# A change to a kernel

A Trainium2 kernel in raw Bass. Each change is traced through the code before it is run; then its result is given, and at the end why.

## The inputs

From the reference program:

~~~python
kernel_name = 'mk_conv_preact_d1_conv_nhwc16_r2_6c1e6b'
_drawn_inputs = setup_inputs
def setup_inputs(seed: int=0):
    np.random.seed(seed)
    _w = jnp.asarray
    def _rec_inputs():
        import jax
        import jax.numpy as jnp
        _gk = jax.random.key(seed)
        x = -0.0002928 + 1 * jax.random.normal(jax.random.fold_in(_gk, 1), (8, 256, 32, 16), jnp.float32)
        return x
    x = _rec_inputs()
    def _L0_conv_setup():
        import jax, jax.numpy as jnp
        import numpy as np
        B, S, C_IN, M = (8, 256, 32, 16)
        C_OUT, N_HEADS = (32, 8)
        C_H = C_OUT * N_HEADS
        def _mv_linear(x, W, b):
            return jnp.einsum('oc,bscm->bsom', W, x) + b[None, None, :, None]
        key = jax.random.key(seed)
        ks = jax.random.split(key, 9)
        scale = 0.02
        return {'x': jax.random.normal(ks[0], (B, S, C_IN, M), dtype=jnp.float32), 'Wq': jax.random.normal(ks[1], (C_H, C_IN), dtype=jnp.float32) * scale, 'bq': jnp.zeros((C_H,), dtype=jnp.float32), 'Wk': jax.random.normal(ks[2], (C_H, C_IN), dtype=jnp.float32) * scale, 'bk': jnp.zeros((C_H,), dtype=jnp.float32), 'Wv': jax.random.normal(ks[3], (C_H, C_IN), dtype=jnp.float32) * scale, 'bv': jnp.zeros((C_H,), dtype=jnp.float32), 'Wo': jax.random.normal(ks[4], (C_OUT, C_H), dtype=jnp.float32) * scale, 'bo': jnp.zeros((C_OUT,), dtype=jnp.float32)}
    _L0_conv_all = _L0_conv_setup()
    _L0_conv_in = {k: v for k, v in _L0_conv_all.items() if k in ('Wq', 'bq', 'Wk', 'bk', 'Wv', 'bv', 'Wo', 'bo')}
    del _L0_conv_all
    return {'x': x, 'L0_conv_Wq': _L0_conv_in['Wq'], 'L0_conv_bq': _L0_conv_in['bq'], 'L0_conv_Wk': _L0_conv_in['Wk'], 'L0_conv_bk': _L0_conv_in['bk'], 'L0_conv_Wv': _L0_conv_in['Wv'], 'L0_conv_bv': _L0_conv_in['bv'], 'L0_conv_Wo': _L0_conv_in['Wo'], 'L0_conv_bo': _L0_conv_in['bo']}
def setup_inputs(seed=0):
    import zlib
    import numpy as np
    out = dict(_drawn_inputs(seed))
    spreads = {'L0_conv_bq': (0.0, 0.388),
     'L0_conv_bk': (0.0, 0.338),
     'L0_conv_bv': (0.0, 0.1),
     'L0_conv_bo': (0.0, 0.1)}
    factors = {'L0_conv_Wq': 8.0, 'L0_conv_Wk': 3.111}
    for name, (base, spread) in spreads.items():
        noise = np.random.default_rng([zlib.crc32(name.encode()), seed]).standard_normal(out[name].shape)
        drawn = base * np.exp(spread * noise) if base else spread * noise
        out[name] = jnp.asarray(drawn.astype(out[name].dtype))
    for name, factor in factors.items():
        out[name] = (out[name] * factor).astype(out[name].dtype)
    return out
~~~

## The kernel

This version passes the check below. Parts that the changes do not touch are left out, as marked.

~~~python
import numpy as np
from contextlib import ExitStack
import concourse.bass as bass
from concourse import mybir
B, S, C, M = 8, 256, 32, 16
CH = 256
G = 8
P = 128
Q = P // C
T = M // Q
SC = S // P
HC = CH // P
PER_GROUP = S * C * (M // G)
EPS = 1e-5
NP = 3
ST = NP * (C + 1)
DIAG = 0
SAME = DIAG + C
MEAN = SAME + P
PICK = MEAN + 2 * P
ONES = PICK + M
LOMASK = ONES + C
OWN = LOMASK + 1
PAIR = OWN + Q
BLO = PAIR + 2
TLO = BLO + 1
PICKT = TLO + 1
NCONST = PICKT + T
ANCHOR = {1: 1, 2: 12, 3: 24, 4: 37, **{j: M * (j - 2) + 3 for j in range(5, B)}}
CHAIN = dict(
    sum_rows=-19, mean=-16, gram=-11, variance=-6, t01_product=0, tb_product=3, t23_product=4,
    sum_groups=-18, read_mean=-15, read_gram=-9, sum_diagonal=-8, read_variance=-5,
    read_t0=1, read_t1=2, read_tb=4, read_t2=5, read_t3=6,
)
NEVER = -1000
HI_FIRST, SPLIT_WQ = 5, 8
EARLY = {
    1: {**CHAIN, **dict(sum_rows=NEVER, mean=NEVER, gram=NEVER, sum_groups=NEVER, read_mean=NEVER, read_gram=NEVER,
                        sum_diagonal=NEVER, variance=-1, read_variance=-1, t23_product=1, tb_product=1,
                        read_t0=0, read_t1=1, read_tb=1, read_t2=2, read_t3=3)},
    2: {**CHAIN, **dict(sum_rows=-11, mean=-9, gram=-7, variance=-4, sum_groups=-11, read_mean=-9,
                        read_gram=-6, sum_diagonal=-5, read_variance=-4)},
    3: {**CHAIN, **dict(sum_rows=-14, mean=-12, gram=-10, sum_groups=-13, read_mean=-11)},
    4: {**CHAIN, **dict(sum_rows=-17, mean=-14, sum_groups=-16, read_mean=-13)},
    5: {**CHAIN, **dict(sum_rows=-18, sum_groups=-17)},
}
OUT = dict(read_acc=3, a_columns=4, read_a=6, weights=12, read_weights=14,
           y01_product=11, read_y01=12, y23_product=15)
OUT_LAST = dict(read_acc=3, a_columns=4, read_a=5, weights=8, read_weights=10,
                y01_product=1, read_y01=3, y23_product=2, read_y23=4,
                y01_second=12, read_y01_second=13, y23_second=13, read_y23_second=14)
def due(step, slot):
    for j, anchor in ANCHOR.items():
        if slot == anchor + EARLY.get(j, CHAIN)[step]:
            return j
    return None
def shape_constants():
# ... lines 58 to 61 left out
    for hf in range(2):
        rows = (p // C) % 2 == hf
        k[rows, MEAN + hf * P:MEAN + (hf + 1) * P] = -1.0 / (PER_GROUP * C)
    for m in range(M):
        k[C * (m % Q) + m // Q, PICK + m] = 1.0
# ... lines 67 to 78 left out
def build(nc, x_rows, x_cols, wq_stack, wq_rep, bq_rep, wk_rep, bk_rep, wv, wo, bv, bo_rep, consts, y_cols):
    f32 = mybir.dt.float32
    f32r = mybir.dt.float32r
    ALU = mybir.AluOpType
    ACT = mybir.ActivationFunctionType
    AX = mybir.AxisListType
    NS = 4
    NE = 2 * Q
    LEAD = 2
    AHEAD = 3
    ctx = ExitStack()
    with ctx:
        def sb(name, shape, dt=f32):
            return ctx.enter_context(nc.sbuf_tensor(name, shape, dt))
        def bank(name):
            return ctx.enter_context(nc.psum_tensor(name, [P, 512], f32))
        def sem(name):
            return ctx.enter_context(nc.semaphore(name))
# ... lines 97 to 105 left out
        bq_rows = sb("bq_rows", [P, T, CH], f32r)
        bk_sb = sb("bk_sb", [P, CH])
        wv_sb = sb("wv_sb", [P, HC, C])
        wo_sb = sb("wo_sb", [P, HC, C])
# ... lines 110 to 116 left out
        xc = sb("xc", [P, SC, M, C + 1])
        xcT = sb("xcT", [P, 2, T, S])
        part = sb("part", [P, G // 2])
        nm = sb("nm", [P, G])
        nm_own = sb("nm_own", [P, T, 2])
        nmT = sb("nmT", [P, B, T])
        gram = sb("gram", [P, T, C + 1])
        gdiag = sb("gdiag", [P, T, C])
        trace = sb("trace", [P, T])
        vare = sb("vare", [P, T])
        rs2 = sb("rs2", [P, T])
        rs = sb("rs", [P, B, T])
        gnorm = sb("gnorm", [P, T, C])
        ssum = sb("ssum", [P, T])
        sblk = sb("sblk", [P, 2, Q, T])
        sblk_first = sb("sblk_first", [P, Q, C // T, T])
        tb_rows = sb("tb_rows", [P, CH])
        tb_hi = sb("tb_hi", [P, CH], f32r)
        tb_st = sb("tb_st", [P, CH], f32r)
        t_sb = sb("t_sb", [P, 2, T + 1, CH])
        t_parts = sb("t_parts", [P, 2, 2, T + 1, CH], f32r)
        stack = sb("stack", [ST, 2, Q, T, CH], f32r)
        negmax = sb("negmax", [P, NS, HC])
        rowsum = sb("rowsum", [P, NE // Q, Q, HC])
        e_sb = sb("e_sb", [P, NE, HC, CH])
        recip = sb("recip", [P, T, Q, HC, C])
# ... lines 143 to 149 left out
        s_bank = [bank(f"s_bank{i}") for i in range(NS)]
        acc = bank("acc")
        bx = bank("bx")
        by = bank("by")
        bz = bank("bz")
        k_loaded = sem("k_loaded")
        bq_loaded = sem("bq_loaded")
# ... lines 157 to 178 left out
        vare_done = sem("vare_done")
# ... lines 180 to 182 left out
        ssum_done = sem("ssum_done")
        sblk_done = sem("sblk_done")
        t01_mm = sem("t01_mm")
        t23_mm = sem("t23_mm")
        tb_mm = sem("tb_mm")
        t_read = sem("t_read")
# ... lines 189 to 212 left out
        def after(eng, s, count):
            if count > 0:
                eng.wait_ge(s, count)
        def rows_of(eng, j):
            eng.wait_ge(xs_loaded[j], 16)
            return xs[:, j]
        def stat_bank(j):
            return acc if j == 1 else bx
        def t23_bank(j):
            return {0: bx}.get(j, bz)
        def y23_bank(j):
            return bx if j >= B - 3 else bz
# ... lines 225 to 232 left out
        def _(sp):
            def load_rows(j):
                sp.dma_start(xs[:, j], x_rows[j]).then_inc(xs_loaded[j], 16)
            def load_cols(j):
                sp.dma_start(xT[:, j], x_cols[j]).then_inc(xT_loaded[j], 16)
            def stack_up(j):
# ... lines 239 to 241 left out
                def high(q):
                    part = t_parts[C * q:C * q + C, side, 0, None, 0:T, :].to_broadcast([C, 2, T, CH])
                    sp.dma_start(stack[0:2 * C, side, q, :, :].bitcast(f32), part.bitcast(f32)
                                 ).then_inc(stacked[side][q], 16)
                def low(q):
                    sp.dma_start(stack[2 * C:3 * C, side, q, :, :].bitcast(f32),
                                 t_parts[C * q:C * q + C, side, 1, 0:T, :].bitcast(f32)).then_inc(stacked[side][q], 16)
                def bias(part):
                    dst = stack[NP * C:NP * C + 2, side] if part == 0 else stack[NP * C + 2:ST, side]
                    src = t_parts[0:2 * M, side, 0, T, :] if part == 0 else t_parts[0:M, side, 1, T, :]
                    sp.dma_start(dst.bitcast(f32), src.bitcast(f32)).then_inc(bias_stacked[side], 16)
                for q in range(Q):
                    high(q)
# ... lines 255 to 259 left out
            def store(j):
                sp.wait_ge(y01_read, j + 1)
                sp.wait_ge(y23_read, j + 1)
                sp.dma_start(y_cols[j], yb[:, j % 2]).then_inc(y_stored[j % 2], 16)
# ... lines 264 to 285 left out
        def _(pe):
            def sum_rows(j):
                src = rows_of(pe, j)
                dst = stat_bank(j)
                if j == 2:
                    pe.wait_ge(t_read, T)
                if j >= 3:
                    pe.wait_ge(vare_done, j)
                for ch in range(SC):
                    for hf in range(2):
                        k = 2 * ch + hf
                        mm = nc.tensor.matmul(dst[C * k:C * k + C, 0:CH], ones_m,
                                              src[:, ch, 8 * hf:8 * hf + 8, :].rearrange("p m c -> p (m c)"),
                                              start=True, stop=True)
                mm.then_inc(part_mm, 1)
            def mean(j):
                pe.wait_ge(part_done, j + 1)
                dst = stat_bank(j)
                for hf in range(2):
                    mm = nc.tensor.matmul(dst[:, 4 * hf:4 * hf + 4], k_sb[:, MEAN + P * hf:MEAN + P * hf + P],
                                          part[:, :], start=True, stop=True)
                mm.then_inc(mean_mm, 1)
            def gram_of(j):
                pe.wait_ge(mean_done, j + 1)
                pe.wait_ge(centred, j + 1)
                if j < 2:
                    pe.wait_ge(centred_by_dve, j + 1)
                if j == 0:
                    pe.wait_ge(set_zeros, 1)
                dst = stat_bank(j)
                for t in range(T):
                    for ch in range(SC):
                        for q in range(Q):
                            mm = nc.tensor.matmul(dst[C * q:C * q + C, (C + 1) * t:(C + 1) * (t + 1)],
                                                  xc[:, ch, Q * t + q, 0:C], xc[:, ch, Q * t + q, :],
                                                  start=(ch == 0), stop=(ch == SC - 1))
                mm.then_inc(gram_mm, 1)
            def variance(j):
                pe.wait_ge(gram_done, j + 1)
                pe.wait_ge(trace_done, j + 1)
                nc.tensor.matmul(stat_bank(j)[:, 0:T], same_m, trace[:, :], start=True, stop=True).then_inc(var_mm, 1)
            def t_product(j, first, done, dst):
                pe.wait_ge(gnorm_done, j + 1)
                if dst is acc:
                    pe.wait_ge(vare_done, 2)
                if first == 0:
                    after(pe, t_read, T * j)
                    after(pe, y23_read, j - 4)
                elif dst is bz:
                    pe.wait_ge(t_read, T * j + 2)
                for i in range(2):
                    for q in range(Q):
                        rows = slice(C * q, C * q + C)
                        mm = nc.tensor.matmul(dst[rows, CH * i:CH * i + CH], gnorm[rows, first + i, :],
                                              wk_sb[rows, :], start=True, stop=True)
                mm.then_inc(done, 1)
            def tb_product(j):
                pe.wait_ge(sblk_done, j + 1)
                after(pe, tb_done, j)
                after(pe, a_done, j - 2)
                nc.tensor.matmul(by[0:2 * M, 0:CH], sblk[:, :, :, :].rearrange("p k q t -> p (k q t)"), wk_sb[:, :],
                                 start=True, stop=True).then_inc(tb_mm, 1)
            def tb_product_first():
                pe.wait_ge(sblk_done, 1)
                nc.tensor.matmul(by[:, 0:CH], sblk_first[:, :, :, :].rearrange("p q k t -> p (q k t)"), wk_sb[:, :],
                                 start=True, stop=True).then_inc(tb_mm, 1)
            def score_first(halves):
                for p, h in halves:
                    t, q = p // Q, p % Q
                    pe.wait_ge(t_read, t + 1)
                    after(pe, exped, p - NS + 1)
                    rows = slice(C * q, C * q + C)
                    nc.tensor.matmul(s_bank[p % NS][:, CH * h:CH * h + CH], wq_sb[rows, P * h:P * h + P],
                                     t_sb[rows, 0, t, :], start=True, stop=False)
                for p, h in halves:
                    t, q = p // Q, p % Q
                    rows = slice(C * q, C * q + NP * T)
                    mm = nc.tensor.matmul(s_bank[p % NS][:, CH * h:CH * h + CH], bq_rows[rows, t, P * h:P * h + P],
                                          tb_st[rows, :], start=False, stop=True)
                    if h == HC - 1:
                        mm.then_inc(scores, 1)
            def score(b, p):
                if b == 0:
                    score_first([(p, 1), (p + 1, 0)] if p + 1 < M else [(p, 1)])
                    return
                side = b % 2
                pe.wait_ge(stacked[side][p % Q], 32 * ((b + 1) // 2))
                pe.wait_ge(bias_stacked[side], 32 * ((b + 1) // 2))
                if b == 1 and p == 0:
                    pe.wait_ge(set_dve, 2)
                n = M * b + p
                after(pe, exped, n - NS + 1)
                for h in range(HC):
                    mm = nc.tensor.matmul(s_bank[p % NS][:, CH * h:CH * h + CH], wq_st[:, P * h:P * h + P],
                                          stack[:, side, p % Q, p // Q, :], start=True, stop=True)
                mm.then_inc(scores, 1)
            def column_sums(b, t, h):
                if h == 0:
                    pe.wait_ge(inverted, T * b + t + 1)
                    if t == 0:
                        after(pe, acc_read, b)
                    if b == 0 and t == 0:
                        pe.wait_ge(t_read, 2 * T)
                for q in range(Q):
                    mm = nc.tensor.matmul(acc[C * q:C * q + C, 0:CH], recip[:, t, q, h, :],
                                          e_sb[:, (Q * t + q) % NE, h, :],
                                          start=(t == 0 and h == 0), stop=(t == T - 1 and h == HC - 1))
                if h == HC - 1:
                    mm.then_inc(summed, 1)
            def a_columns(j):
                if j == 0:
                    pe.wait_ge(set_pool, 1)
                pe.wait_ge(acc_read, j + 1)
                pe.wait_ge(tb_done, min(j + 3, B))
                after(pe, beff_done, j)
                for h in range(HC):
                    mm = nc.tensor.matmul(by[:, M * h:M * h + M], a_sb[:, P * h:P * h + P], pick_m,
                                          start=True, stop=True)
                mm.then_inc(a_mm, 1)
            def weights(j):
                pe.wait_ge(ws_done, j + 1)
                pe.wait_ge(a_done, j + 1)
                pe.wait_ge(tb_done, min(j + 4, B))
                for h in range(HC):
                    for q in range(Q):
                        nc.tensor.matmul(by[C * q:C * q + C, 0:T * C], wv_sb[:, h, :], ws[:, h, :, q, :],
                                         start=(h == 0), stop=(h == HC - 1))
                for h in range(HC):
                    for q in range(Q):
                        a_q = aT[:, h, :].rearrange("p (t q) -> p t q", q=Q)[:, :, q]
                        mm = nc.tensor.matmul(by[C * q:C * q + C, P:P + T], wobv[:, h, :], a_q,
                                              start=(h == 0), stop=(h == HC - 1))
                mm.then_inc(w_mm, 1)
            def y_product(j, first, done):
                pe.wait_ge(wf_done, j + 1)
                pe.wait_ge(xcT_done, j + 1)
                dst = bz if first == 0 else y23_bank(j)
                pe.wait_ge(t_read, T * (min(j + 5, B) if j < B - 3 else B))
                after(pe, y01_read, j)
                after(pe, y23_read, j)
                if first == 2 and dst is bz:
                    pe.wait_ge(y01_read, j + 1)
                if dst is bx:
                    pe.wait_ge(vare_done, B)
                for i in range(2):
                    for q in range(Q):
                        rows = slice(C * q, C * q + C)
                        mm = nc.tensor.matmul(dst[rows, S * i:S * i + S], wf[rows, j % 2, first + i, :],
                                              xcT[rows, j % 2, first + i, :], start=True, stop=True)
                mm.then_inc(done, 1)
            def element(b):
                last = b == B - 1
                at = OUT_LAST if last else OUT
                for p in range(M):
                    slot = M * b + p
                    if p + AHEAD < M:
                        score(b, p + AHEAD)
                    elif not last:
                        score(b + 1, p + AHEAD - M)
                    if (j := due("sum_rows", slot)) is not None:
                        sum_rows(j)
                    if slot >= Q + 1 and p % Q in (1, 2):
                        n = (slot - Q - 1) // Q
                        column_sums(n // T, n % T, p % Q - 1)
                    if b >= 1 and p == at["a_columns"]:
                        a_columns(b - 1)
                    if (j := due("mean", slot)) is not None:
                        mean(j)
                    if (j := due("t01_product", slot)) is not None:
                        t_product(j, 0, t01_mm, bz)
                    if (j := due("tb_product", slot)) is not None:
                        tb_product(j)
                    if (j := due("t23_product", slot)) is not None:
                        t_product(j, 2, t23_mm, bz)
                    if (j := due("gram", slot)) is not None:
                        gram_of(j)
                    if b >= 1 and p == at["weights"]:
                        weights(b - 1)
                    if b >= 2 and p == at["y01_product"]:
                        y_product(b - 2, 0, y01_mm)
                    if (j := due("variance", slot)) is not None:
                        variance(j)
                    if b >= 2 and p == at["y23_product"]:
                        y_product(b - 2, 2, y23_mm)
                    if last and p == at["y01_second"]:
                        y_product(b - 1, 0, y01_mm)
                    if last and p == at["y23_second"]:
                        y_product(b - 1, 2, y23_mm)
            pe.wait_ge(k_loaded, 16)
            sum_rows(0)
            mean(0)
            sum_rows(1)
            gram_of(0)
            mean(1)
            variance(0)
            pe.wait_ge(w_loaded, 16 * 8)
            t_product(0, 0, t01_mm, bz)
            tb_product_first()
            t_product(0, 2, t23_mm, t23_bank(0))
            pe.wait_ge(bq_done, 1)
            pe.wait_ge(tb_split, 2)
            score_first([(0, 0)])
            score(0, 0)
            gram_of(1)
            for p in range(1, AHEAD):
                score(0, p)
            for b in range(B):
                element(b)
            for h in range(HC):
                column_sums(B - 1, T - 1, h)
            a_columns(B - 1)
            weights(B - 1)
            y_product(B - 1, 0, y01_mm)
            y_product(B - 1, 2, y23_mm)
        @block.vector
        def _(dve):
            def sum_groups(j):
                dve.wait_ge(part_mm, j + 1)
                after(dve, mean_mm, j)
                nc.vector.tensor_reduce(part[:, :], stat_bank(j)[:, 0:CH].rearrange("p (g e) -> p g e", g=G // 2),
                                        op=ALU.add, axis=AX.X).then_inc(part_done, 1)
            def read_mean(j):
                dve.wait_ge(mean_mm, j + 1)
                after(dve, centred, j)
                after(dve, nm_own_done, j)
                nc.vector.tensor_copy(nm[:, :], stat_bank(j)[:, 0:G]).then_inc(mean_done, 1)
            def read_gram(j):
                dve.wait_ge(gram_mm, j + 1)
                after(dve, sblk_done, j)
                nc.vector.tensor_copy(gram[:, :, :].rearrange("p t c -> p (t c)"),
                                      stat_bank(j)[:, 0:T * (C + 1)]).then_inc(gram_done, 1)
            def sum_diagonal(j):
                dve.wait_ge(diag_done, j + 1)
                nc.vector.tensor_reduce(trace[:, :], gdiag[:, :, :], op=ALU.add, axis=AX.X).then_inc(trace_done, 1)
            def read_variance(j):
                dve.wait_ge(var_mm, j + 1)
                after(dve, rs_done, j)
                nc.vector.tensor_scalar(vare[:, :], stat_bank(j)[:, 0:T], EPS, None, ALU.add).then_inc(vare_done, 1)
            def read_t(j, t):
                dve.wait_ge(t01_mm if t < 2 else t23_mm, j + 1)
                dve.wait_ge(ssum_done, j + 1)
                after(dve, parts_done, j - 2)
                if j == 2:
                    dve.wait_ge(scores, M)
                src = bz if t < 2 else t23_bank(j)
                mm = nc.vector.scalar_tensor_tensor(t_sb[:, j % 2, t, :], bk_sb[:, :], ssum[:, t:t + 1],
                                                    src[:, CH * (t % 2):CH * (t % 2) + CH], ALU.mult, ALU.add)
                mm.then_inc(t_read, 1)
            def read_tb(j):
                dve.wait_ge(tb_mm, j + 1)
                after(dve, parts_done, j - 2)
                nc.vector.scalar_tensor_tensor(t_sb[0:2 * M, j % 2, T, :], bk_sb[0:2 * M, :], rows_all[0:2 * M, :],
                                               by[0:2 * M, 0:CH], ALU.mult, ALU.add).then_inc(tb_done, 1)
            def high_part(j):
                dve.wait_ge(t_read, T * (j + 1))
                dve.wait_ge(tb_done, j + 1)
                nc.vector.tensor_copy(t_parts[:, j % 2, 0].rearrange("p t n -> p (t n)"),
                                      t_sb[:, j % 2].rearrange("p t n -> p (t n)")).then_inc(hi_done, 1)
            def maximum(b, p):
                dve.wait_ge(scores, M * b + p + 1)
                nc.vector.tensor_reduce(negmax[:, p % NS, :],
                                        s_bank[p % NS][:, :].rearrange("p (h n) -> p h n", h=HC),
                                        op=ALU.max, axis=AX.X, negate=True).then_inc(maxed, 1)
            def invert(b, t):
                dve.wait_ge(exped, M * b + Q * (t + 1))
                nc.vector.reciprocal(recip[:, t, :, :, t], rowsum[:, t % 2, :, :]).then_inc(inverted, 1)
            def read_acc(j):
                dve.wait_ge(summed, T * (j + 1))
                after(dve, a_mm, j)
                nc.vector.tensor_copy(a_sb[:, :], acc[:, 0:CH]).then_inc(acc_read, 1)
            def read_a(j):
                dve.wait_ge(a_mm, j + 1)
                after(dve, w_mm, j)
                nc.vector.tensor_copy(aT[:, :, :].rearrange("p h m -> p (h m)"),
                                      by[:, 0:HC * M]).then_inc(a_done, 1)
            def read_weights(j):
                dve.wait_ge(w_mm, j + 1)
                dve.wait_ge(rs_done, j + 1)
                after(dve, wf_done, j)
                nc.vector.tensor_tensor(wn[:, :, :], by[:, 0:T * C].rearrange("p (t c) -> p t c", t=T),
                                        rs[:, j, :, None].to_broadcast([P, T, C]), ALU.mult).then_inc(wn_done, 1)
            def read_bias(j):
                dve.wait_ge(w_mm, j + 1)
                dve.wait_ge(mean_cols_done, j + 1)
                after(dve, y01_read, j - 1)
                after(dve, y23_read, j - 1)
                nc.vector.scalar_tensor_tensor(beff[:, j % 2, :], by[:, P:P + T], bo_sb[:, :], nmT[:, j, :],
                                               ALU.add, ALU.subtract).then_inc(beff_done, 1)
            def read_y23(j):
                dve.wait_ge(y23_mm, j + 1)
                dve.wait_ge(beff_done, j + 1)
                after(dve, y_stored[j % 2], 16 * (j // 2))
                nc.vector.tensor_tensor(yb[:, j % 2, 2:4, :],
                                        y23_bank(j)[:, :].rearrange("p (i s) -> p i s", i=2),
                                        beff[:, j % 2, 2:4, None].to_broadcast([P, 2, S]), ALU.add
                                        ).then_inc(y23_read, 1)
            def element(b):
                last = b == B - 1
                at = OUT_LAST if last else OUT
                for p in range(M):
                    slot = M * b + p
                    if p + LEAD < M:
                        maximum(b, p + LEAD)
                    elif not last:
                        maximum(b + 1, p + LEAD - M)
                    if slot >= Q + 1 and p % Q == 1:
                        n = (slot - Q - 1) // Q
                        invert(n // T, n % T)
                    if slot == HI_FIRST:
                        high_part(1)
                    if slot == SPLIT_WQ:
                        split_wq()
                    if b >= 3 and p == 0:
                        read_y23(b - 3)
                    if (j := due("sum_groups", slot)) is not None:
                        sum_groups(j)
                    if b >= 1 and p == at["read_acc"]:
                        read_acc(b - 1)
                    if (j := due("read_t0", slot)) is not None:
                        read_t(j, 0)
                    if (j := due("read_mean", slot)) is not None:
                        read_mean(j)
                    if (j := due("read_t1", slot)) is not None:
                        read_t(j, 1)
                    if b >= 1 and p == at["read_a"]:
                        read_a(b - 1)
                    if (j := due("read_tb", slot)) is not None:
                        read_tb(j)
                    if (j := due("read_t2", slot)) is not None:
                        read_t(j, 2)
                    if (j := due("read_t3", slot)) is not None:
                        read_t(j, 3)
                    if (j := due("read_gram", slot)) is not None:
                        read_gram(j)
                    if (j := due("sum_diagonal", slot)) is not None:
                        sum_diagonal(j)
                    if (j := due("read_variance", slot)) is not None:
                        read_variance(j)
                    if b >= 1 and p == at["read_weights"]:
                        read_weights(b - 1)
                        read_bias(b - 1)
                    if last and p == at["read_y23"]:
                        read_y23(b - 2)
                    if last and p == at["read_y23_second"]:
                        read_y23(b - 1)
            def centre_chunk(j):
                dve.wait_ge(mean_done, j + 1)
                after(dve, gram_mm, j)
                shift = nm[:, :, None, None].to_broadcast([P, G, M // G, C])
                nc.vector.tensor_tensor(xc[:, 0, :, 0:C].rearrange("p (g k) c -> p g k c", g=G),
                                        rows_of(dve, j)[:, 0].rearrange("p (g k) c -> p g k c", g=G), shift, ALU.add
                                        ).then_inc(centred_by_dve, 1)
            def split_wq():
                dve.wait_ge(w_loaded, 16 * 8)
                nc.vector.tensor_copy(wq_hi[:, :], wq_raw[:, :]).then_inc(set_dve, 1)
                dve.wait_ge(set_dve, 1)
                nc.vector.scalar_tensor_tensor(wq_st[:, :], wq_hi[:, :].bitcast(f32),
                                               k_sb[0:ST, LOMASK:LOMASK + 1], wq_raw[:, :], ALU.mult, ALU.add
                                               ).then_inc(set_dve, 1)
            def split_bq():
                dve.wait_ge(bq_loaded, 16)
                nc.vector.tensor_copy(bq_hi[:, :], bq_sb[:, :]).then_inc(bq_split, 1)
                dve.wait_ge(bq_split, 1)
                nc.vector.scalar_tensor_tensor(bq_st[:, :], bq_hi[:, :].bitcast(f32), k_sb[:, BLO:BLO + 1], bq_sb[:, :],
                                               ALU.mult, ALU.add).then_inc(bq_split, 1)
            def diagonal_first():
                dve.wait_ge(gram_mm, 1)
                nc.vector.tensor_tensor(gdiag[:, :, :], bx[:, 0:T * (C + 1)].rearrange("p (t c) -> p t c", t=T)[:, :, 0:C],
                                        diag_m[:, None, :].to_broadcast([P, T, C]), ALU.mult
                                        ).then_inc(diag_done, 1)
            def scaled_first():
                dve.wait_ge(vare_done, 1)
                nc.vector.reciprocal(rs2[:, :], vare[:, :]).then_inc(rs2_done, 1)
                dve.wait_ge(rs2_done, 1)
                nc.vector.tensor_tensor(gnorm[:, :, :], gram[:, :, 0:C], rs2[:, :, None].to_broadcast([P, T, C]),
                                        ALU.mult).then_inc(gnorm_done, 1)
            def read_tb_first():
                dve.wait_ge(tb_mm, 1)
                nc.vector.scalar_tensor_tensor(tb_rows[:, :], bk_sb[:, :], rows_all[:, :], by[:, 0:CH],
                                               ALU.mult, ALU.add).then_inc(tb_done, 1)
                dve.wait_ge(tb_done, 1)
                nc.vector.tensor_copy(tb_hi[:, :], tb_rows[:, :]).then_inc(tb_split, 1)
                dve.wait_ge(tb_split, 1)
                nc.vector.scalar_tensor_tensor(tb_st[:, :], tb_hi[:, :].bitcast(f32), k_sb[:, TLO:TLO + 1], tb_rows[:, :],
                                               ALU.mult, ALU.add).then_inc(tb_split, 1)
            dve.wait_ge(k_loaded, 16)
            sum_groups(0)
            split_bq()
            read_mean(0)
            centre_chunk(0)
            sum_groups(1)
            diagonal_first()
            read_gram(0)
            sum_diagonal(0)
            read_mean(1)
            read_variance(0)
            scaled_first()
            centre_chunk(1)
            dve.wait_ge(w_loaded, 16 * 8)
            dve.wait_ge(set_zeros, 2)
            read_t(0, 0)
            read_tb_first()
            read_t(0, 1)
            read_t(0, 2)
            read_t(0, 3)
            maximum(0, 0)
            read_gram(1)
            sum_diagonal(1)
            maximum(0, 1)
            for b in range(B):
                element(b)
            def scale_wo_last(j):
                dve.wait_ge(a_done, j + 1)
                dve.wait_ge(w_mm, j)
                nc.vector.tensor_tensor(ws[:, :, :, :, :].rearrange("p h t q c -> p h (t q) c"),
                                        wo_sb[:, :, None, :].to_broadcast([P, HC, M, C]),
                                        aT[:, :, :, None].to_broadcast([P, HC, M, C]), ALU.mult
                                        ).then_inc(ws_done, 1)
            def add_identity_last(j):
                dve.wait_ge(wn_done, j + 1)
                nc.vector.tensor_tensor(wf[:, j % 2], wn[:, :, :], diag_m[:, None, :].to_broadcast([P, T, C]),
                                        ALU.add).then_inc(wf_done, 1)
            invert(B - 1, T - 1)
# ... lines 709 to 716 left out
        def _(act):
            def exponentials(b, p):
                n = M * b + p
                act.wait_ge(maxed, n + 1)
                if p % Q == 0:
                    after(act, summed, T * b + p // Q - 1)
                for h in range(HC):
                    last = nc.scalar.activation(e_sb[:, p % NE, h, :], s_bank[p % NS][:, CH * h:CH * h + CH],
                                                ACT.Exp, bias=negmax[:, p % NS, h:h + 1],
                                                accum_out=rowsum[:, p // Q % 2, p % Q, h:h + 1])
                last.then_inc(exped, 1)
            def read_y01(j):
                act.wait_ge(y01_mm, j + 1)
                act.wait_ge(beff_done, j + 1)
                after(act, y_stored[j % 2], 16 * (j // 2))
                for i in range(2):
                    last = nc.scalar.activation(yb[:, j % 2, i, :], bz[:, S * i:S * i + S], ACT.Identity,
                                                bias=beff[:, j % 2, i:i + 1])
                last.then_inc(y01_read, 1)
            def element(b):
                last = b == B - 1
                at = OUT_LAST if last else OUT
                for p in range(M):
                    exponentials(b, p)
                    if b >= 2 and p == at["read_y01"]:
                        read_y01(b - 2)
                    if last and p == at["read_y01_second"]:
                        read_y01(b - 1)
            act.dma_start(k_sb[:, :], consts).then_inc(k_loaded, 16)
            act.dma_start(bq_sb[:, :], bq_rep).then_inc(bq_loaded, 16)
            for dst, src in ((wk_sb, wk_rep), (bk_sb, bk_rep), (wq_sb, wq_rep), (wq_raw, wq_stack),
                             (bv_sb, bv), (bo_sb, bo_rep)):
                act.dma_start(dst[:, :], src).then_inc(w_loaded, 16)
            for dst, src in ((wo_sb, wo), (wv_sb, wv)):
                act.dma_start(dst[:, :, :], src.rearrange("(h p) c -> p h c", p=P)).then_inc(w_loaded, 16)
            nc.scalar.preload_act_table(ACT.Exp)
            for b in range(B):
# ... lines 754 to 756 left out
        def _(pool):
            def centre_rows(j, chunks=range(SC)):
                pool.wait_ge(mean_done, j + 1)
                src = rows_of(pool, j)
                after(pool, gram_mm, j)
                for ch in chunks:
                    shift = nm[:, :, None, None].to_broadcast([P, G, M // G, C])
                    last = nc.gpsimd.tensor_tensor(
                        xc[:, ch, :, 0:C].rearrange("p (g k) c -> p g k c", g=G),
                        src[:, ch, :, :].rearrange("p (g k) c -> p g k c", g=G), shift, ALU.add)
                last.then_inc(centred, 1)
            def column_means(j):
                after(pool, mean_cols_done, j)
                nc.gpsimd.tensor_tensor(nm_own[:, :, :], nm[:, :].rearrange("p (t k) -> p t k", k=2),
                                        pair_m[:, None, :].to_broadcast([P, T, 2]), ALU.mult).then_inc(nm_own_done, 1)
                pool.wait_ge(nm_own_done, j + 1)
                nc.gpsimd.tensor_tensor(nmT[:, j, :], nm_own[:, :, 0], nm_own[:, :, 1], ALU.add
                                        ).then_inc(mean_cols_done, 1)
            def diagonal(j):
                pool.wait_ge(gram_done, j + 1)
                after(pool, trace_done, j)
                nc.gpsimd.tensor_tensor(gdiag[:, :, :], gram[:, :, 0:C],
                                        diag_m[:, None, :].to_broadcast([P, T, C]), ALU.mult
                                        ).then_inc(diag_done, 1)
            def power(j):
                pool.wait_ge(vare_done, j + 1)
                nc.gpsimd.tensor_tensor(rs[:, j, :], vare[:, :], half[:, :], ALU.pow).then_inc(rs_done, 1)
            def scaled_gram(j):
                pool.wait_ge(rs_done, j + 1)
                nc.gpsimd.tensor_tensor(rs2[:, :], rs[:, j, :], rs[:, j, :], ALU.mult).then_inc(rs2_done, 1)
                pool.wait_ge(rs2_done, j + 1)
                after(pool, t23_mm, j)
                nc.gpsimd.tensor_tensor(gnorm[:, :, :], gram[:, :, 0:C],
                                        rs2[:, :, None].to_broadcast([P, T, C]), ALU.mult).then_inc(gnorm_done, 1)
            def scaled_sums(j):
                pool.wait_ge(rs_done, j + 1)
                after(pool, tb_mm, j)
                after(pool, t_read, T * j)
                nc.gpsimd.tensor_tensor(ssum[:, :], gram[:, :, C], rs[:, j, :], ALU.mult).then_inc(ssum_done, 1)
                pool.wait_ge(ssum_done, j + 1)
                if j == 0:
                    shape = [P, Q, C // T, T]
                    nc.gpsimd.tensor_tensor(sblk_first[:, :, :, :], ssum[:, None, None, :].to_broadcast(shape),
                                            own_m[:, :, None, None].to_broadcast(shape), ALU.mult
                                            ).then_inc(sblk_done, 1)
                    return
                nc.gpsimd.tensor_tensor(sblk[:, :, :, :], ssum[:, None, None, :].to_broadcast([P, 2, Q, T]),
                                        own_m[:, None, :, None].to_broadcast([P, 2, Q, T]), ALU.mult
                                        ).then_inc(sblk_done, 1)
            def high_part(j):
                pool.wait_ge(t_read, T * (j + 1))
                pool.wait_ge(tb_done, j + 1)
                nc.gpsimd.tensor_copy(t_parts[:, j % 2, 0].rearrange("p t n -> p (t n)"),
                                      t_sb[:, j % 2].rearrange("p t n -> p (t n)")).then_inc(hi_done, 1)
            def low_part(j):
                pool.wait_ge(hi_done, j)
                nc.gpsimd.tensor_tensor(t_parts[:, j % 2, 1], t_sb[:, j % 2], t_parts[:, j % 2, 0].bitcast(f32),
                                        ALU.subtract).then_inc(parts_done, 1)
            def centre_cols(j):
                pool.wait_ge(xT_loaded[j], 16)
                pool.wait_ge(mean_cols_done, j + 1)
                after(pool, y23_mm, j - 1)
                nc.gpsimd.tensor_tensor(xcT[:, j % 2], xT[:, j], nmT[:, j, :, None].to_broadcast([P, T, S]), ALU.add
                                        ).then_inc(xcT_done, 1)
            def scale_wo(j):
                pool.wait_ge(a_done, j + 1)
                after(pool, w_mm, j)
                nc.gpsimd.tensor_tensor(ws[:, :, :, :, :].rearrange("p h t q c -> p h (t q) c"),
                                        wo_sb[:, :, None, :].to_broadcast([P, HC, M, C]),
                                        aT[:, :, :, None].to_broadcast([P, HC, M, C]), ALU.mult
                                        ).then_inc(ws_done, 1)
            def add_identity(j):
                pool.wait_ge(wn_done, j + 1)
                after(pool, y23_mm, j - 1)
                nc.gpsimd.tensor_tensor(wf[:, j % 2], wn[:, :, :], diag_m[:, None, :].to_broadcast([P, T, C]),
                                        ALU.add).then_inc(wf_done, 1)
            nc.gpsimd.memset(half[:, :], -0.5)
            nc.gpsimd.memset(rows_all[:, :], float(S))
            nc.gpsimd.memset(t_sb[:, :, T, :], 0.0)
            nc.gpsimd.memset(xc[:, :, :, C:C + 1], 1.0).then_inc(set_zeros, 1)
            nc.gpsimd.memset(recip[:, :, :, :, :], 0.0).then_inc(set_zeros, 1)
            pool.wait_ge(bq_split, 2)
            nc.gpsimd.tensor_tensor(bq_rows[:, :, :], bq_st[:, None, :].bitcast(f32).to_broadcast([P, T, CH]),
                                    k_sb[:, PICKT:PICKT + T, None].to_broadcast([P, T, CH]), ALU.mult
                                    ).then_inc(bq_done, 1)
            centre_rows(0, chunks=(1,))
            column_means(0)
            centre_rows(1, chunks=(1,))
            power(0)
            scaled_sums(0)
            column_means(1)
            diagonal(1)
            power(1)
            scaled_gram(1)
            scaled_sums(1)
            pool.wait_ge(w_loaded, 16 * 8)
            for h in range(HC):
                last = nc.gpsimd.tensor_scalar(wobv[:, h], wo_sb[:, h, :], bv_sb[:, h:h + 1], 0.0, ALU.mult, ALU.add)
            last.then_inc(set_pool, 1)
            centre_rows(2)
            column_means(2)
            diagonal(2)
            low_part(1)
# ... lines 860 to 862 left out
            def element(b):
                if b >= 1:
                    centre_cols(b - 1)
                if b + 3 < B:
                    centre_rows(b + 3)
                    column_means(b + 3)
                if b >= 1:
                    scale_wo(b - 1)
                if b + 3 < B:
                    diagonal(b + 3)
                if b + 2 < B:
                    high_part(b + 2)
                    low_part(b + 2)
                if b + 3 < B:
                    power(b + 3)
                    scaled_gram(b + 3)
                    scaled_sums(b + 3)
                if b >= 1:
                    add_identity(b - 1)
                if b == B - 1:
                    centre_cols(b)
            for b in range(B):
                element(b)
def kernel(x, L0_conv_Wq, L0_conv_bq, L0_conv_Wk, L0_conv_bk, L0_conv_Wv, L0_conv_bv, L0_conv_Wo, L0_conv_bo):
# ... lines 887 to 890 left out
    arrays = {
# ... lines 892 to 901 left out
        "bo_rep": np.tile(bo, Q)[:, None],
# ... lines 903 to 906 left out
    args = [nc.dram_tensor(name, a.shape, mybir.dt.from_np(a.dtype), kind="ExternalInput").ap()
            for name, a in arrays.items()]
    y = nc.dram_tensor("y_cols", (B, P, T, S), mybir.dt.float32, kind="ExternalOutput").ap()
# ... lines 910 to 913 left out
~~~

## The check

Each version is built for the chip and then run in the instruction-level simulator with its race detector on. The run must end, and the outputs must be finite and agree with the reference within bounds. A version can fail by a data race, a semaphore race, a deadlock, NaN or inf, wrong values, a read of memory that it has not written, or a refusal by the build. The simulator fills memory that was never written with NaN and refuses most reads of bytes that still belong to an earlier tile. The race detector takes semaphore waits and drains, with what follows from them, as order. Queue order serves between TensorE's matmuls and transposes, except in the row-tile case below; on another engine it does not order a compute instruction's write after an earlier compute instruction's read, whatever the distance. It also counts as data races, when nothing orders them, two engines on one PSUM bank and 32-partition quadrant, reads included; two matmuls from different row tiles of one tiling mode into one bank and quadrant; and two Pool instructions in which different Q7 cores both read or both write the same 16 partitions, the cores being counted from each operand's start partition. A wait on an engine's compute instruction covers its earlier compute instructions. Most reads of SBUF or PSUM bytes last written under another tensor's name are refused, padding included.

## Change 1, to the kernel above

~~~diff
--- before.py
+++ after.py
@@ -36,8 +36,8 @@
 HI_FIRST, SPLIT_WQ = 5, 8
 EARLY = {
     1: {**CHAIN, **dict(sum_rows=NEVER, mean=NEVER, gram=NEVER, sum_groups=NEVER, read_mean=NEVER, read_gram=NEVER,
-                        sum_diagonal=NEVER, variance=-1, read_variance=-1, t23_product=1, tb_product=1,
-                        read_t0=0, read_t1=1, read_tb=1, read_t2=2, read_t3=3)},
+                        sum_diagonal=NEVER, variance=-1, read_variance=-1, t23_product=2, tb_product=1,
+                        read_t0=0, read_t1=1, read_tb=2, read_t2=3, read_t3=4)},
     2: {**CHAIN, **dict(sum_rows=-11, mean=-9, gram=-7, variance=-4, sum_groups=-11, read_mean=-9,
                         read_gram=-6, sum_diagonal=-5, read_variance=-4)},
     3: {**CHAIN, **dict(sum_rows=-14, mean=-12, gram=-10, sum_groups=-13, read_mean=-11)},
@@ -326,8 +326,6 @@
                 nc.tensor.matmul(stat_bank(j)[:, 0:T], same_m, trace[:, :], start=True, stop=True).then_inc(var_mm, 1)
             def t_product(j, first, done, dst):
                 pe.wait_ge(gnorm_done, j + 1)
-                if dst is acc:
-                    pe.wait_ge(vare_done, 2)
                 if first == 0:
                     after(pe, t_read, T * j)
                     after(pe, y23_read, j - 4)
@@ -385,7 +383,7 @@
                     if t == 0:
                         after(pe, acc_read, b)
                     if b == 0 and t == 0:
-                        pe.wait_ge(t_read, 2 * T)
+                        pe.wait_ge(vare_done, 2)
                 for q in range(Q):
                     mm = nc.tensor.matmul(acc[C * q:C * q + C, 0:CH], recip[:, t, q, h, :],
                                           e_sb[:, (Q * t + q) % NE, h, :],
~~~

### Trace

1. The diff, hunk by hunk.
 - Hunk 1: in `EARLY[1]`, `t23_product` goes 1 to 2, `read_tb` 1 to 2, `read_t2` 2 to 3 and `read_t3` 3 to 4. It touches `bz`, `by`, `t_sb[:, 1]` and semaphores `t23_mm`, `t_read`, `tb_done`.
 - Hunk 2: in `t_product`, the `if dst is acc` wait on `vare_done` goes.
 - Hunk 3: in `column_sums`, at b == 0, t == 0, the wait `t_read >= 2 * T` becomes `vare_done >= 2`. It guards bank `acc`.

2. Slots for hunk 1. `due` matches `slot == anchor + EARLY[j][step]`, and `ANCHOR[1]` is 1. For j = 1:
 - PE: variance slot 0, t01 slot 1, tb slot 2, t23 slot 3 (formerly 2).
 - DVE: read_variance slot 0, read_t0 slot 1, read_t1 slot 2, read_tb slot 3 (formerly 2), read_t2 slot 4 (formerly 3), read_t3 slot 5 (formerly 4).
 
 All lie in element(0), so each is still issued once.

3. Does the PE side still order `bz`? `t_product(1, 2, t23_mm, bz)` has `first != 0` and `dst is bz`, so it waits `t_read >= T * j + 2` = 6 with T = 16 // 4 = 4. read_t(0, 0..3) gives 4, read_t(1, 0) and read_t(1, 1) give 6. Both reads are issued by DVE slot 2, so the wait is reachable and covers both reads of the first half of the products. read_t(1, 2) then waits `t23_mm >= 2`. That closes `bz`.

4. Does tb stay ordered? `tb_product(1)` at slot 2 waits `tb_done >= 1`, met by `read_tb_first`. read_tb(1) waits `tb_mm >= 2` and raises `tb_done` to 2. It moved later, and the next user of `by` for tb, tb_product(2), waits `after(pe, tb_done, j)` = 2. Closed by that line.

5. Who consumes the moved reads? On DVE, `if slot == HI_FIRST: high_part(1)` with `HI_FIRST` = 5. Its first line is `dve.wait_ge(t_read, T * (j + 1))`, which is 8. Its second is `dve.wait_ge(tb_done, j + 1)`, which is 2; read_tb at slot 3 meets that one. The question is whether `t_read` is 8 when slot 5 reaches the call.

6. DVE count by hand:
 - Prologue: 4.
 - Slot 1: read_t(1, 0), 5.
 - Slot 2: read_t(1, 1), 6.
 - Slot 4: read_t(1, 2), 7.
 - Slot 5 runs in text order: `maximum(0, 7)`; then `invert(0, 0)`, as 5 >= Q + 1 and 5 % 4 == 1; then `high_part(1)`; and only further down `if (j := due("read_t3", slot))`, which is read_t(1, 3).
 
 So `high_part(1)` waits for 8 while the eighth increment sits behind it on the same queue. Formerly read_t3 fell in slot 4, ahead of it.

7. Can another engine supply the increment? The printed code increments `t_read` only in `read_t`, a DVE function: `mm.then_inc(t_read, 1)`. No printed Pool, PE, or ACT line raises it. The Trainium skill's PSUM page describes VectorE's queue as strict FIFO, so read_t(1, 3) cannot pass the blocked wait. DVE stops at slot 5 for good.

8. Is that point reached? DVE slot 5 needs `scores` 8 for maximum(0, 7). PE issues score(0, 7) at slot 4, through score_first's `[(7, 1), (8, 0)]`. Its waits reach `exped` >= 8 - 4 + 1 = 5, which comes from exponentials(0, 4) after `maxed` 5, issued on DVE at slot 2. invert(0, 0) needs `exped` 4. t01 and t23 need steps 3 and 4, and `gnorm_done` 2 from Pool. Nothing stops DVE earlier on the printed lines.

9. Rest of the machine after that: maxed ends at 8, so ACT stops after exponentials(0, 7) and PE stops when score needs a later `exped`. Pool's `low_part(1)` waits `hi_done >= 1`, which never comes. Stores never start.

10. Hunk 2: callers pass `bz` or `t23_bank(j)`, which is `bx` for j = 0 and `bz` otherwise. `acc` never arrives, so the removed branch never emitted a wait. No effect.

11. Hunk 3: `acc` is stat bank only for j = 1. Its last such reader is read_variance(1), which increments `vare_done` to 2 on DVE; earlier readers sum_groups(1), read_gram(1) and read_mean(1) precede on the same engine and are covered by that wait. column_sums(0, 0, 0) at slot 5 waits `vare_done >= 2` and `inverted >= 1`, so no access to `acc` is left open. The removed wait of 8 carried nothing else: `recip` and `e_sb` are ordered by `inverted`.

12. Weighing: hunks 2 and 3 close. No race shows before slot 5. The certain event is that DVE waits at `high_part(1)` for `t_read` 8 with only 7 attainable, on every schedule. Left-out lines (`kernel`, `stack_up` and others) do not lie on this path. The forecast is a deadlock.

Verdict before the run: it deadlocks (chance of passing: 2 in 100).

### Result

The version deadlocked.

~~~text
DeadlockException: Deadlock detected!
simulate(): machine quiescent with 13 timeline(s) still parked — deadlock:
  Core 0: DVE waits for an instruction of its own.
  Core 0: DVE is stuck at I-2232 (EventSemaphore, just before kernel.py:540): t_read (Sem147) is 7 and must be >= 8. DVE I-2236 (TensorScalarPtr, kernel.py:529) would add 1, but comes 3 instructions after this wait, on the same engine; 24 more instructions would add to it.
  Core 0: SP is stuck at I-58 (DMACopy, kernel.py:244): hi_done (Sem149) is 0 and must be >= 1. PL I-3441 (TensorCopy, kernel.py:807) would add 1, but comes 18 instructions after I-3410, where PL is stuck; 6 more instructions would add to it.
  Core 0: ACT is stuck at I-2925 (EventSemaphore, just before kernel.py:722): maxed (Sem162) is 8 and must be >= 9. DVE I-2238 (TensorReduce, kernel.py:544) would add 1, but comes 4 instructions after I-2232, where DVE is stuck; 119 more instructions would add to it.
  Core 0: PE is stuck at I-469 (Matmult, kernel.py:356): exped (Sem163) is 8 and must be >= 9. ACT I-2927 (Activation, kernel.py:722) would add 1, but comes 2 instructions after I-2925, where ACT is stuck; 119 more instructions would add to it.
  Core 0: PL is stuck at I-3410 (EventSemaphore, just before kernel.py:776): gram_done (Sem134) is 2 and must be >= 3. DVE I-2241 (TensorCopy, kernel.py:513) would add 1, but comes 6 instructions
~~~

## Trying a fix

Step 6 found this: `t_read` 7 against 8 is `high_part(1)` at slot 5 ahead of `read_t(1, 3)`, set off by `read_t3=4`. The call must follow that read. `HI_FIRST` = 6 supplies this and keeps all moved slots; later elements use Pool's `high_part`.

~~~diff
--- before.py
+++ after.py
@@ -34,5 +34,5 @@
 )
 NEVER = -1000
-HI_FIRST, SPLIT_WQ = 5, 8
+HI_FIRST, SPLIT_WQ = 6, 8
 EARLY = {
     1: {**CHAIN, **dict(sum_rows=NEVER, mean=NEVER, gram=NEVER, sum_groups=NEVER, read_mean=NEVER, read_gram=NEVER,
~~~

At slot 6 all eight `t_read` increments and both `tb_done` increments are already issued, so `high_part(1)` can run. It still precedes `read_gram(2)` in that slot, while Pool's `diagonal(2)` and `low_part(1)` only wait for it. PE needs the stacked parts first at slot 13. The remaining risk is an order that the old wait in `column_sums` supplied; `vare_done >= 2` covers bank `acc`, and `t_product(2, 0, ...)` waits for `t_read` 8 itself. Chance of passing: 94 in 100.

The patched version passed the check.

The run confirms that the circular wait is gone and that all three hunks pass together; the patched version was not run on a chip. The patch cures the fault and keeps the whole change. It gives up one slot of lead for `high_part(1)`. By the printed order, moving that call below the `read_t3` branch would also serve (not run). In the forecast, "only wait for it" does not fit `diagonal(2)`, which waits on `gram_done`, raised by `read_gram(2)`. Hunk 3 was not tested alone.

## Why change 1 failed

A wait must not precede, on its own engine's queue, an increment that it needs. The rule comes from the code's issue order: the body of DVE's `element` places the `HI_FIRST` call above the `read_t` calls. Before the change, `read_t3=3` put the last read one slot ahead of that call. The Trainium skill's PSUM page calls VectorE's queue strict FIFO, so a chip would hang too (not run).

The trace in hindsight. Step 6 decided it, and the message bears it out.

Step 9 is false in one place: "Pool's `low_part(1)` waits `hi_done >= 1`". Pool does not get that far. It parks earlier, in `diagonal(2)`, on `gram_done` 2 of 3; the engine waiting for `hi_done` is SP.

Step 7's search among printed lines is settled by the message, which lists the next increment on DVE. The access that hunk 3 guards (step 11) was already issued in the failing run: PE parks on `exped` 9, in the `score(0, 11)` call of slot 8, after `column_sums(0, 0, 0)` at slot 5. The patched version ran to its end with that hunk in place and no race.

To carry over. When a schedule-table entry moves a producer to a later slot, compare it with hard-coded slots such as `HI_FIRST`; if both fall in one slot on one engine, the text order inside the loop body decides whether the wait precedes its own increment, and if the producer falls in a later slot than the wait, it always does.
